# A change to a kernel

A Trainium2 kernel in raw Bass. Each change is traced through the code before it is run; then its result is given, and at the end why.

## The inputs

From the reference program:

~~~python
kernel_name = 'mk_recurrent_d1_jaxref_r8_94d95e'
~~~

The reference program's inputs, by name, type and shape:

~~~text
L0_attn_x: float32 [4, 512, 256]
L0_attn_Wq: float32 [256, 2048]
L0_attn_Wk: float32 [256, 512]
L0_attn_Wv: float32 [256, 512]
L0_attn_Wo: float32 [2048, 256]
L0_ffn_gate_w: float32 [16, 256]
L0_ffn_w_gate_up: float32 [16, 256, 352]
L0_ffn_w_down: float32 [16, 176, 256]
L0_ffn_shared_gate_up: float32 [256, 704]
L0_ffn_shared_down: float32 [352, 256]
~~~

## The kernel

This version passes the check below. Parts that the changes do not touch are left out, as marked.

~~~python
from contextlib import ExitStack
import concourse.bass as bass
from concourse import mybir
F32 = mybir.dt.float32
F16 = mybir.dt.float16
BF16 = mybir.dt.bfloat16
U32 = mybir.dt.uint32
ACT = mybir.ActivationFunctionType
ALU = mybir.AluOpType
AX = mybir.AxisListType
P = 128
B, S, D = 4, 512, 256
KC = D // P
TOK = B * S
NT = TOK // P
QT = S // P
NH, NKV, DH = 16, 4, 128
GH = NH // NKV
NG = B * NKV
E_ROUTED, INTER, TOP_K = 16, 176, 2
E_SHARED = 2
HC = INTER // 2
GU = 2 * INTER
WG, WD = KC * GU, 2 * D
WE = WG + WD
SHARED_ROWS = [min(P, E_SHARED * INTER - c * P) for c in range(-(-E_SHARED * INTER // P))]
SHARED_WG = E_SHARED * WG
SHARED_W = SHARED_WG + len(SHARED_ROWS) * D
assert SHARED_W <= E_SHARED * WE and len(SHARED_ROWS) <= 4 and SHARED_ROWS[:-1] == [P] * (len(SHARED_ROWS) - 1)
R_TILES = (TOP_K * TOK + E_ROUTED * (P - 1)) // P
E_GROUPS = -(-R_TILES // 4)
DX = D + 2
SH_STEPS = E_SHARED * NT
SH_FIRST = 20
SH_TILES = SH_FIRST // E_SHARED
ROUTED_END = SH_FIRST + R_TILES
STEPS = SH_STEPS + R_TILES
FILLS = 4
FILL_TILES = -(-R_TILES // FILLS)
SKIP = R_TILES % E_SHARED
# ... lines 41 to 49 stand in the diff
SCORE_UNITS = [[(3, 0)], [(2, 0), (0, 384)], [(1, 0)]]
PT_UNITS = [[(0, 0)], [(1, 0), (3, 384)], [(2, 0)]]
PT_AT = {0: 0, 1: 512, 3: 896, 2: 1024}
PT_UNIT_COLS = [(0, 512), (512, 512), (1024, 256)]
P_AT = [0, 128, 384, 768]
PCOLS = 1280
ITEMS_PROLOGUE = ["q0", "k", "q1", "q2", "q3"]
ITEMS_FIRST = ["q0", "v", "x10", "q1", "x11", "x20", "k", "x21", "x30", "q2", "q3", "x31"]
ITEMS_LOGITS = ["q0", "v", "g0", "q1", "o0", "g1", "k", "o1", "g2", "q2", "o2", "q3", "o3", "g3"]
ITEMS_RANK = ["q0", "v", "rank", "q1", "o0", "k", "o1", "q2", "o2", "q3", "o3"]
ITEMS_TILE = ["q0", "v", "q1", "o0", "k", "o1", "q2", "o2", "q3", "o3", "tile"]
ITEMS_LOOP = ["q0", "v", "q1", "o0", "k", "o1", "q2", "o2", "q3", "o3"]
ITEMS_LAST = ["v", "o0", "o1", "o2", "o3"]
ITEMS_EPILOGUE = ["o0", "o1", "o2", "o3"]
X_AT = [["x10"], ["x11", "x20"], ["x21", "x30"], ["x31"]]
SCATTER_FROM, LOOP_FROM, LATE = 6, 7, NG - 2
assert 2 * (LATE - SCATTER_FROM) == NT
ROT = ["q0", "q1", "k", "q2", "q3"]
ROT_BUF = {"q0": 0, "q1": 1, "q2": 0, "k": 2, "q3": 1}
ROT_BUF_PROLOGUE = {**ROT_BUF, "q2": 2}
EARLY_ITEMS = [ITEMS_FIRST, ITEMS_LOGITS, ITEMS_LOOP, ITEMS_LOOP, ITEMS_RANK, ITEMS_LOOP, ITEMS_TILE]
WEIGHTS_AT = {(0, 1): 4, (0, 3): 5, (1, 1): 6, (1, 3): 7, (2, 1): 8, (3, 3): 9}
WEIGHTS_HI_AT = {(0, 0): 4, (0, 2): 5, (1, 0): 6, (1, 2): 7, (2, 0): 8, (3, 1): 9}
WEIGHTS_BY = [4, 6, 8, 9, 10, 10, 10]
class Round:
    def __init__(self, i, kind="loop"):
        self.i, self.kind = i, kind
        self.first, self.last, self.prologue = kind == "first", kind == "last", kind == "prologue"
        self.early = i if isinstance(i, int) and 0 <= i < LOOP_FROM else None
        self.late = kind == "late"
# ... lines 80 to 107 left out
class Step:
    def __init__(self, n, like):
        self.n, self.like = n, like
        self.gu = like < STEPS
        self.t = self.projects(1)
        self.y = self.projects(LAG)
        self.after = like - ROUTED_END - FIRST_PAIR if like >= ROUTED_END else -GROUPS
    def projects(self, back):
        m = self.like - back
        return 0 <= m < STEPS and (self.routed(back) or self.place(back) % E_SHARED == E_SHARED - 1)
    def layers(self, back):
        if self.routed(back):
            return self.n - (back + SH_FIRST - SH_TILES - 1)
        m = self.like - back
        return (m + 1) // E_SHARED if m < SH_FIRST else SH_TILES + R_TILES + (m + 1 - ROUTED_END) // E_SHARED
    def parity(self, back):
        m = self.like - back
        return (m - SH_FIRST + SH_TILES + 1 if self.routed(back) else self.layers(back)) % 2
    def routed(self, back=0):
        return SH_FIRST <= self.like - back < ROUTED_END
    def tile(self, back=0):
        if self.routed(back):
            return self.n - (back + SH_FIRST)
        return (self.n - back if self.like - back < SH_FIRST else self.n - (back + R_TILES)) // E_SHARED
    def place(self, back=0):
        m = self.like - back
        return m + SKIP if m >= ROUTED_END else m
    def pair(self, back):
        return self.place(back) % 4 - (E_SHARED - 1)
    def ring(self, of, back=0):
        return (self.like - back) % of
def ffn_steps(step):
    for n in range(STEPS):
        step(Step(n, n))
    for n in range(STEPS, STEPS + LAG):
        step(Step(n, n))
def build(nc, x, wq, wk, wv, wo, gate_t, w_gate_up, w_down, shared_gu, shared_down, rope, ident, mask, iota, tri, rows, digits, out):
    with ExitStack() as ctx:
# ... lines 146 to 149 left out
        ident_f = sb("ident_f", [P, P], F32)
# ... lines 151 to 159 left out
        row_id = sb("row_id", [P, TOP_K * NT + FILL_TILES], F32)
# ... lines 161 to 176 left out
        sel_both = sb("sel", [P, TOP_K, NT, E_ROUTED], F32)
        sel = [sel_both[:, n] for n in range(TOP_K)]
        sel_b = sb("sel_b", [P, NT * E_ROUTED], BF16)
        prob = sb("prob", [P, NT, E_ROUTED], F32)
        pick_both = sb("pick", [P, TOP_K, NT, E_ROUTED], F32)
        pick = [pick_both[:, n] for n in range(TOP_K)]
        zsum = sb("zsum", [P, NT], F32)
        weight = sb("weight", [P, TOP_K, NT], F32)
# ... lines 185 to 191 left out
        rows_out = compare[:, 0:TOP_K * DX].rearrange("p (n d) -> p n d", d=DX)
        rows_hi = rows_out[:, :, 0:D // 2].bitcast(F16)
        rows_lo = rows_out[:, :, D // 2:D].bitcast(BF16)
        slot_now = sb("slot_now", [P, TOP_K], U32)
        slot_to = sb("slot_to", [P, NT, TOP_K], F32)
        tags = sb("tags", [P, NT, TOP_K, 2], F32)
# ... lines 198 to 201 left out
        before = sb("before", [P, E_ROUTED], F32)
# ... lines 203 to 233 left out
        taken[0] = 0
        expert_at = carve(E_ROUTED * WE, F32)
        expert_s = [expert_at.bitcast(F16), expert_at.bitcast(BF16)]
        xT_from = taken[0]
        xT = [split(KC * P) for _ in range(4)]
        xT_all = [arena[:, xT_from + r * KC * P:xT_from + (r + 1) * KC * P].bitcast(BF16) for r in range(4)]
        ys = carve(4 * D, F32).rearrange("p (r d) -> p r d", r=4)
        sg = carve(2 * INTER, F32).rearrange("p (r n) -> p r n", r=2)
        hid = carve(4 * INTER, F32)
        hT = [w.rearrange("p (r n) -> p r n", r=4) for w in split(4 * 2 * P)]
        hT_flat = [w.rearrange("p r n -> p (r n)") for w in hT]
        AHEAD = early_free // WE
        ROT_FROM = rot_from // WE
        GATED = STEPS + LAG - ROUTED_END - FIRST_PAIR - 1
        assert GATED >= EARLY_GROUPS
        HI_STEPS = [5 * n // 3 for n in range(E_ROUTED - AHEAD)]
        assert HI_STEPS[-1] < SH_FIRST
        nmax = sb("nmax", [P, 2, QT], F32)
        waited = sb("waited", [P, 2, len(SCORE_UNITS)], F32)
        rsum = sb("rsum", [P, 2, QT], F32)
        rinv = sb("rinv", [P, 2, QT], F32)
        x_back = stage[:, 0:NT * D].rearrange("p (t d) -> p t d", d=D)
        back = expert_at[:, 0:NT * TOP_K * D].rearrange("p (t k d) -> p t k d", t=NT, k=TOP_K)
        xs_dram = nc.dram_tensor("xs_dram", (R_TILES * P, DX), F32).ap()
        ys_dram = nc.dram_tensor("ys_dram", ((TOP_K * NT + R_TILES) * P, D), F32).ap()
        bank = [ctx.enter_context(nc.psum_tensor(f"bank{n}", [P, 512], F32)) for n in range(8)]
        score_bank, pt_bank, o_bank, misc_bank = bank[0:3], bank[3:5], bank[5], bank[6:8]
        gu_bank, hT_bank, y_bank = bank[0:2], bank[2:4], bank[4:6]
# ... lines 262 to 267 stand in the diff
        w_hi, w_lo = sem("w_hi"), sem("w_lo")
        var_ready, rooted = sem("var_ready"), sem("rooted")
        gate_lo, scaled, xn_first, xn_ready, xnT_ps, xnT_hi, xnT_lo = sem("gate_lo"), sem("scaled"), sem("xn_first"), sem("xn_ready"), sem("xnT_ps"), sem("xnT_hi"), sem("xnT_lo")
        rt, topped, rt_shift, rt_exp, rt_sum = sem("rt"), sem("topped"), sem("rt_shift"), sem("rt_exp"), sem("rt_sum")
        indexed, picked, differ, selected, chosen, weighed, tagged = (
            sem("indexed"), sem("picked"), sem("differ"), sem("selected"), sem("chosen"), sem("weighed"), sem("tagged"))
        scanned, ranked, held_ready, over_ready, tiles_known, offset_ready, slotted, to_sum = (
            sem("scanned"), sem("ranked"), sem("held_ready"), sem("over_ready"), sem("tiles_known"), sem("offset_ready"), sem("slotted"), sem("to_sum"))
        copied, placed, rows_written = sem("copied"), sem("placed"), sem("rows_written")
        slots_ready, tile_known = sem("slots_ready"), sem("tile_known")
        rows_ready, rows_split, scattered, rows_known = sem("rows_ready"), sem("rows_split"), sem("scattered"), sem("rows_known")
        meta_in = sem("meta_in")
        scores, maxed, exped, inverted, normed = sem("scores"), sem("maxed"), sem("exped"), sem("inverted"), sem("normed")
        pt_ps, pt_hi, pt_lo = sem("pt_ps"), sem("pt_hi"), sem("pt_lo")
        pv, o_hi, o_lo = sem("pv"), sem("o_hi"), sem("o_lo")
        misc_ps, misc_free = sem("misc_ps"), sem("misc_free")
        rot_add, rot_hi, rot_lo, v_hi = sem("rot_add"), sem("rot_hi"), sem("rot_lo"), sem("v_hi")
        shared_in, shared_hi, shared_w = sem("shared_in"), sem("shared_hi"), sem("shared_w")
        expert_in = [sem(f"expert_in{n}") for n in range(ERING)]
        expert_hi, expert_low = sem("expert_hi"), sem("expert_low")
        xs_in = [sem(f"xs_in{n}") for n in range(4)]
        ys_out = [sem(f"ys_out{n}") for n in range(4)]
        ys_ready = sem("ys_ready")
        gu_ps, silued, hidden, hT_ps, hT_hi, hT_lo, down_ps, y_done = (
            sem("gu_ps"), sem("silued"), sem("hidden"), sem("hT_ps"), sem("hT_hi"), sem("hT_lo"), sem("down_ps"), sem("y_done"))
        back_in = [sem(f"back_in{n}") for n in range(GROUPS)]
        x_again, late_sum, late_out = sem("x_again"), sem("late_sum"), sem("late_out")
        pair_sum, ffn_sum, gate_act, gated, summed, stored = sem("pair_sum"), sem("ffn_sum"), sem("gate_act"), sem("gated"), sem("summed"), sem("stored")
        PASSES = ((0, 0), (0, 1), (1, 0))
        W_CHUNKS = ["k", "q0", "v", "q1", "q2", "o0", "q3", "o1", "o2", "o3"]
        N_CHUNKS = len(W_CHUNKS)
        W_FIRST = 4
        def w_split(n):
            name = W_CHUNKS[n]
            dst = {"k": wkv_s, "v": wkv_s, "q": wq_s, "o": wo_s}[name[0]]
            at = {"k": 0, "v": 1}[name] if len(name) == 1 else int(name[1])
            return [t[:, at * SCOLS:(at + 1) * SCOLS] for t in dst]
        def w_stage(n):
            return stage[:, n % NSTG * SCOLS:(n % NSTG + 1) * SCOLS]
        X_TILES = (slice(0, QT), slice(QT, 2 * QT), slice(2 * QT, NT))
        LN_TILES = (slice(0, QT), slice(QT, NT))
        SCATTERED = 16 * TOP_K * NT
        fill = s_sb[:, 0:FILL_TILES * DX].rearrange("p (t d) -> p t d", d=DX)
        def o_cols(rd, j):
            return bass.ds(((rd.i + (j < 0)) % 2) * (GH * S) + j % GH * S, S)
        SHARED_AT = (ERING - E_SHARED) * WE
        def shared_parts(half):
            middle, full = SHARED_W // 2, SHARED_W - D
            parts = ((P, 0, middle),) if half == 0 else ((P, middle, full), (SHARED_ROWS[-1], full, SHARED_W))
            return [(slice(0, rows_), slice(a, b), slice(SHARED_AT + a, SHARED_AT + b)) for rows_, a, b in parts]
        def expert_parts(e):
            st, at = e % ERING * WE, 2 * e * WE
            for rows_, a, b in ((slice(0, P), 0, WG), (slice(0, HC), WG, WE)):
                yield stage[rows_, st + a:st + b], expert_s[0][rows_, at + a:at + b], expert_s[1][rows_, at + WE + a:at + WE + b]
        TE = [P, NT, E_ROUTED]
        EM = [P, E_ROUTED, E_ROUTED]
# ... lines 324 to 333 stand in the diff
                return [(slice(0, HC), slice(at, at + 2 * P), slice(0, 2 * P))]
            at, full = st.pair(1) * 2 * P, (len(SHARED_ROWS) - 1) * P
            return [(slice(0, P), slice(at, at + full), slice(0, full)),
                    (slice(0, SHARED_ROWS[-1]), slice(at + full, at + full + P), slice(full, full + P))]
        block = ctx.enter_context(nc.Block())
        @block.sync
        def _(sp):
            x_t, x_at = x.rearrange("b (t p) d -> p (b t) d", p=P), x_sb.rearrange("p (t d) -> p t d", d=D)
            def load_weights(n):
                name = W_CHUNKS[n]
                if name[0] == "o":
                    host = wo[int(name[1]) * GH * DH:(int(name[1]) + 1) * GH * DH, :].rearrange("(h p) n -> p h n", p=P)
                else:
                    host = {"k": wk, "v": wv, "q": wq}[name[0]].rearrange("(c p) n -> p c n", p=P)
                    if name[0] == "q":
                        host = host[:, :, int(name[1]) * GH * DH:(int(name[1]) + 1) * GH * DH]
                if n >= NSTG:
                    sp.wait_ge(w_lo, n - NSTG + 1)
                sp.dma_start(w_stage(n).rearrange("p (c n) -> p c n", n=host.shape[2]), host).then_inc(stage_in[n % NSTG], 16)
            def load_x(g):
                sp.dma_start(x_at[:, X_TILES[g]], x_t[:, X_TILES[g]]).then_inc(x_in[g], 16)
            load_x(0)
            sp.dma_start(ident_f[:], ident).then_inc(ident_in, 16)
            load_weights(0)
            load_weights(1)
            load_x(1)
            load_x(2)
            sp.dma_start(tab[:], rope.rearrange("a p s -> p a s")).then_inc(tab_in, 16)
            for n in range(2, W_FIRST):
                load_weights(n)
            for dst, host in ((mask_f, mask), (tri_f, tri), (iota_f[:], iota), (row_id[:], rows), (digit[:], digits)):
                sp.dma_start(dst, host).then_inc(const_in, 16)
            for n in range(W_FIRST, N_CHUNKS):
                load_weights(n)
            sp.wait_ge(filled, 1)
            xs_tiles = xs_dram.rearrange("(t p) d -> p t d", p=P)
            for c in range(FILLS):
                n = min(FILL_TILES, R_TILES - c * FILL_TILES)
                sp.dma_start(xs_tiles[:, c * FILL_TILES:c * FILL_TILES + n], fill[:, 0:n]).then_inc(fill_out, 16)
            sp.wait_ge(w_lo, N_CHUNKS)
            for half in range(E_SHARED):
                for c in range(KC):
                    at = SHARED_AT + half * WG + c * GU
                    sp.dma_start(stage[:, at:at + GU].rearrange("p (w n) -> p w n", w=2),
# ... lines 378 to 380 left out
            sp.dma_start(stage[:, at:at + full * D].rearrange("p (c n) -> p c n", c=full),
                         shared_down[0:full * P, :].rearrange("(c p) n -> p c n", p=P)).then_inc(shared_in, 16)
            sp.dma_start(stage[0:SHARED_ROWS[-1], at + full * D:at + (full + 1) * D], shared_down[full * P:, :]).then_inc(shared_in, 16)
            for e in range(E_ROUTED):
                if e == ERING - E_SHARED:
                    sp.wait_ge(shared_w, 2)
                if e >= ERING:
                    sp.wait_ge(expert_low, e - ERING + 1)
                at = e % ERING * WE
                sp.dma_start(stage[:, at:at + WG].rearrange("p (c n) -> p c n", c=KC),
                             w_gate_up[e].rearrange("(c p) n -> p c n", p=P)).then_inc(expert_in[e % ERING], 16)
                sp.dma_start(stage[0:HC, at + WG:at + WE].rearrange("p (c n) -> p c n", c=2),
                             w_down[e].rearrange("(c p) n -> p c n", p=HC)).then_inc(expert_in[e % ERING], 16)
                if e == ERING - 1:
                    sp.wait_ge(scattered, SCATTERED)
                    sp.dma_start(meta[:], xs_tiles[:, :, D:DX]).then_inc(meta_in, 16)
            def load_rows(m, k):
                host = xs_dram[bass.ds(m * P, P), 0:D].bitcast(BF16)
                sp.dma_start_transpose(xT_all[k].rearrange("p (c t) -> p c t", t=P), host).then_inc(xs_in[k], 16)
            sp.wait_ge(misc_free, ATTENTION_ITEMS)
            for m in range(4):
                load_rows(m, m)
            for m in range(4, R_TILES):
                sp.wait_ge(gu_ps, SH_FIRST + m - 3)
                load_rows(m, m % 4)
            sp.wait_ge(expert_low, E_ROUTED)
            sp.dma_start(x_back, x_t).then_inc(x_again, 16)
            sp.wait_ge(down_ps, SH_TILES + R_TILES)
            for n in range(4):
                sp.wait_ge(ys_out[n], 16 * ((R_TILES + 3 - n) // 4))
            ys_t = ys_dram[0:TOP_K * TOK, :].rearrange("(t p k) d -> p t k d", p=P, k=TOP_K)
            for g in range(GROUPS):
# ... lines 413 to 426 stand in the diff
            pool.memset(ones_b[:], 1.0).then_inc(zeroed, 1)
            pool.memset(mask_b[:, 0:S - P], 0.0).then_inc(mask_zero, 1)
            def weights_lo(n):
                hi, lo = w_split(n)
                pool.wait_ge(w_hi, n + 1)
                pool.tensor_tensor(lo, w_stage(n), hi, ALU.subtract).then_inc(w_lo, 1)
            for n in range(W_FIRST - 1):
                weights_lo(n)
            def rotate_sum(name, item):
                buf = ROT_BUF[name]
                pool.wait_ge(misc_free, item)
                pool.tensor_tensor(rot_a[buf], rot_a[buf], rot_b[buf], ALU.add).then_inc(rot_add, 1)
            def rotate_lo(name, count, bufs=ROT_BUF):
                buf = bufs[name]
                dst = kT[1] if name == "k" else qT[1][:, int(name[1]) * S:(int(name[1]) + 1) * S]
                hi = kT[0] if name == "k" else qT[0][:, int(name[1]) * S:(int(name[1]) + 1) * S]
                pool.wait_ge(rot_hi, count)
                pool.tensor_tensor(dst, rot_a[buf], hi, ALU.subtract).then_inc(rot_lo, 1)
            def divide(h, par):
                pool.wait_ge(inverted, h + 1)
                for qt in range(QT):
                    pr = probs[par][:, P_AT[qt]:P_AT[qt] + (qt + 1) * P]
                    ins = pool.tensor_tensor(pr, pr, rinv[:, par, qt:qt + 1].to_broadcast([P, (qt + 1) * P]), ALU.mult)
                ins.then_inc(normed, 1)
            rotate_lo("q0", PROLOGUE.rot("q0"))
            rotate_lo("k", PROLOGUE.rot("k"))
            rotate_sum("q1", PROLOGUE.item("q1"))
            rotate_lo("q1", PROLOGUE.rot("q1"))
# ... lines 455 to 458 left out
            pool.tensor_copy(fill[:, :, D + 1], row_id[:, TOP_K * NT:TOP_K * NT + FILL_TILES]).then_inc(filled, 1)
# ... lines 460 to 469 left out
            def rows_low(t):
                token = xn[:, bass.ds(t * D, D)].rearrange("p (o d) -> p o d", o=1).to_broadcast([P, TOP_K, D])
                pool.tensor_tensor(rows_lo, token, rows_hi, ALU.subtract).then_inc(rows_split, 1)
            def scatter(halves=range(TOP_K)):
# ... lines 474 to 479 left out
            def choose():
# ... lines 481 to 483 left out
                for n in range(TOP_K):
# ... lines 485 to 489 left out
            def weigh():
                pool.wait_ge(rt_exp, 1)
                for n in range(TOP_K):
                    ins = pool.tensor_tensor(pick[n], sel[n], prob[:], ALU.mult)
# ... lines 494 to 499 left out
            def tag():
                pool.wait_ge(rt_sum, 2)
                for n in range(TOP_K):
                    pool.tensor_tensor(tags[:, :, n, 0], weight[:, n, :], zsum[:], ALU.mult)
# ... lines 504 to 506 left out
                pool.tensor_scalar(steps128[:], iota_f[:, 0:E_ROUTED], float(P), None, ALU.mult)
# ... lines 508 to 513 left out
            def slots():
# ... lines 515 to 517 left out
                pool.tensor_scalar(offset[:], offset[:], float(P), None, ALU.mult).then_inc(offset_ready, 1)
# ... lines 519 to 523 left out
                for n in range(TOP_K):
                    ins = pool.tensor_tensor(pick[n], sel[n], slot[:], ALU.mult)
                ins.then_inc(to_sum, 1)
            def ahead_of_division(rd, j):
                if j == 1 and rd.late:
                    shared_lo(0)
                if j == 3 and rd.late:
# ... lines 531 to 586 left out
            round_(Round(LATE, "late"))
# ... lines 588 to 595 left out
            def add_pair(g):
                t = ffn_rows(g)
                pool.wait_ge(back_in[g], 16)
                pool.tensor_tensor(back[:, t, 0, :], back[:, t, 0, :], back[:, t, 1, :], ALU.add).then_inc(pair_sum, 1)
            def add_x(g):
                s = s_sb[:, ffn_cols(g)].rearrange("p (t d) -> p t d", d=D)
                if g == 0:
                    pool.wait_ge(x_again, 16)
                pool.wait_ge(gated, g + 1)
                pool.tensor_tensor(s, s, x_back[:, ffn_rows(g), :], ALU.add).then_inc(summed, 1)
            for g in range(EARLY_GROUPS):
                add_pair(g)
            for g in range(EARLY_GROUPS):
                add_x(g)
        @block.scalar
        def _(act):
# ... lines 612 to 639 left out
            act.copy(ident_b[:], ident_f[:]).then_inc(const_cast, 1)
# ... lines 641 to 663 left out
            def set_out(t):
                act.wait_ge(tagged, 1)
                act.wait_ge(slots_ready, 1)
                if not isinstance(t, int) or t > 0:
                    act.wait_ge(scattered, t * (16 * TOP_K))
                act.copy(rows_hi, xn[:, bass.ds(t * D, D)].rearrange("p (o d) -> p o d", o=1).to_broadcast([P, TOP_K, D]))
# ... lines 670 to 702 left out
            def round_(rd):
                for j in range(GH - 1):
# ... lines 705 to 710 left out
                    if j == 0:
# ... lines 712 to 725 left out
                        if rd.late:
# ... lines 727 to 741 left out
                    if rd.late and j == 1:
# ... lines 743 to 766 left out
            round_(Round(LATE, "late"))
# ... lines 768 to 771 left out
            def step(st):
                n = st.n
                if st.gu:
                    act.wait_ge(gu_ps, n + 1)
                    act.activation(sg[:, st.ring(2), :], gu_bank[st.ring(2)][:, 0:INTER], ACT.Silu).then_inc(silued, 1)
                if st.t:
                    act.wait_ge(hT_ps, st.layers(1))
                    for rows_, to, at in hidden_parts(st):
                        ins = act.copy(hT_flat[0][rows_, to], hT_bank[st.parity(1)][rows_, at])
                    ins.then_inc(hT_hi, 1)
                if st.y and st.routed(LAG):
                    m = st.tile(LAG)
                    act.wait_ge(down_ps, st.layers(LAG))
                    if st.like - LAG - SH_FIRST >= 4:
                        act.wait_ge(ys_out[st.ring(4, LAG)], stored_rows(st))
                    act.activation(ys[:, st.ring(4, LAG), :], y_bank[st.parity(LAG)][:, 0:D], ACT.Copy,
                                   scale=meta[:, bass.ds(m, 1), 0]).then_inc(ys_ready, 1)
                if st.like == SH_FIRST - 2:
                    act.wait_ge(meta_in, 16)
                    act.copy(row_u[:], meta[:, :, 1]).then_inc(rows_known, 1)
                if st.like in HI_STEPS:
                    expert_hi_part(HI_STEPS.index(st.like) + AHEAD)
                if 0 <= st.after - 1 < EARLY_GROUPS:
                    gate(st.after - 1)
            def gate(g):
                if g < EARLY_GROUPS:
                    act.wait_ge(ffn_sum, g + 1)
                    if g > 0:
                        act.wait_ge(gated, g)
# ... lines 801 to 813 stand in the diff
            chain = [0]
            def then(ins):
                chain[0] += 1
                ins.then_inc(rt, 1)
                dve.wait_ge(rt, chain[0])
            dve.wait_ge(const_cast, 1)
            dve.tensor_tensor(gate_s[1][:], gate_f[:].rearrange("p c e -> p (c e)"), gate_s[0][:], ALU.subtract).then_inc(gate_lo, 1)
            def statistics(g):
                dve.wait_ge(x_in[g], 16)
                for t in range(NT)[X_TILES[g]]:
                    ins = dve.bn_stats(stats[:, t, :], x_sb[:, t * D:(t + 1) * D])
                then(ins)
            def variances(g):
                for t in range(NT)[LN_TILES[g]]:
                    ins = dve.bn_aggr(mv[:, t, :], stats[:, t, :])
                then(ins)
                dve.tensor_scalar(var[:, LN_TILES[g]], mv[:, LN_TILES[g], 1], EPS, None, ALU.add).then_inc(var_ready, 1)
            def invert_roots(g):
                t = LN_TILES[g]
                v, r, inv = var[:, t], root[:, t], rstd[:, t]
                dve.wait_ge(rooted, g + 1)
                then(dve.reciprocal(inv, r))
                then(dve.tensor_tensor(r, inv, inv, ALU.mult))
                then(dve.tensor_tensor(r, r, v, ALU.mult))
                then(dve.tensor_scalar(r, r, -0.5, 1.5, ALU.mult, ALU.add))
                then(dve.tensor_tensor(inv, inv, r, ALU.mult))
            def normalise_first():
                for t in range(QT):
                    dve.tensor_scalar(xn_t[:, t, :], x_sb[:, t * D:(t + 1) * D], mv[:, t, 0:1], rstd[:, t:t + 1],
                                      ALU.subtract, ALU.mult).then_inc(xn_first, 1)
            def shifts():
                t = LN_TILES[1]
                then(dve.tensor_tensor(shift[:, t], mv[:, t, 0], rstd[:, t], ALU.mult))
                dve.tensor_scalar(shift[:, t], shift[:, t], -1.0, None, ALU.mult).then_inc(scaled, 1)
# ... lines 848 to 880 left out
            def sum_weights():
                dve.wait_ge(weighed, 1)
                for n in range(TOP_K):
# ... lines 884 to 896 left out
            def place(part):
                if part == 0:
                    dve.wait_ge(over_ready, 1)
                    dve.tensor_scalar(over, over, 0.0, None, ALU.is_gt).then_inc(placed, 1)
                if part == 1:
                    dve.wait_ge(placed, 1)
                    dve.tensor_reduce(tiles[:], over, AX.X, ALU.add).then_inc(placed, 1)
                if part == 2:
                    dve.wait_ge(placed, 2)
                    dve.tensor_tensor_scan(tiles_to[:], tiles[:], tiles[:], 0.0, ALU.add, ALU.max).then_inc(tiles_known, 1)
                if part == 3:
                    dve.wait_ge(to_sum, 1)
                    for n in range(TOP_K):
                        ins = dve.tensor_reduce(slot_to[:, :, n], pick[n], AX.X, ALU.add)
                    ins.then_inc(slots_ready, 1)
            def tile_experts(part):
                if part == 0:
# ... lines 914 to 916 left out
                if part == 1:
                    dve.wait_ge(placed, 3)
                    dve.tensor_reduce(tile_e[:], before[:], AX.X, ALU.add).then_inc(placed, 1)
                if part == 2:
# ... lines 921 to 925 left out
            def rotate_products(name, item, bank_n, freed, inverted_head=None, bufs=ROT_BUF):
# ... lines 927 to 931 left out
                dve.tensor_tensor(rot_a[buf], ps[:], tab[:, cos, :], ALU.mult)
# ... lines 933 to 935 left out
                dve.tensor_tensor(rot_b[buf][0:half, :], ps[half:DH, :], tab[half:DH, sin, :], ALU.mult)
                dve.tensor_tensor(rot_b[buf][half:DH, :], ps[0:half, :], tab[0:half, sin, :], ALU.mult).then_inc(misc_free, 1)
# ... lines 938 to 1072 left out
                rope("q3", None if rd.last else (rd.head(GH), 0))
                probs_lo(rd.head(3), 3, (2,))
                if rd.first:
                    x_items_lo(rd, X_AT[3])
                else:
                    add_projection(rd, 3)
                if rd.early == 1:
                    logits(rd, 3)
                if rd.early == 6:
                    tile_groups(rd)
            round_(Round(0, "first"))
            for n in range(1, LOOP_FROM):
                round_(Round(n, "pair" if n == SCATTER_FROM else "loop"))
            with dve.Fori(LOOP_FROM, LATE) as i:
                round_(Round(i, "pair"))
            round_(Round(LATE, "late"))
            round_(Round(NG - 1, "last"))
            output_lo(EPILOGUE, -1)
            for q in range(QT):
                add_projection(EPILOGUE, q)
            def add_shared(g):
                t = ffn_rows(g)
                y = y_sb[:, ffn_cols(g)].rearrange("p (t d) -> p t d", d=D)
                dve.wait_ge(y_done, (g + 1) * BACK)
                dve.wait_ge(pair_sum, g + 1)
                dve.tensor_tensor(y, y, back[:, t, 0, :], ALU.add).then_inc(ffn_sum, 1)
            def multiply(g):
                s = s_sb[:, ffn_cols(g)]
# ... lines 1101 to 1107 stand in the diff
                dve.wait_ge(gated, g + 1)
                dve.tensor_tensor(s, s, x_back[:, ffn_rows(g), :], ALU.add).then_inc(late_out, 1)
            def end_parts(n):
                if 0 <= n < EARLY_GROUPS:
                    add_shared(n)
                if 0 <= n - 2 < EARLY_GROUPS:
                    multiply(n - 2)
            def step(st):
                n = st.n
                if st.gu:
                    dve.wait_ge(silued, n + 1)
                    dve.tensor_tensor(hid[:, st.place() % 4 * INTER:(st.place() % 4 + 1) * INTER], gu_bank[st.ring(2)][:, INTER:GU], sg[:, st.ring(2), :], ALU.mult).then_inc(hidden, 1)
                if st.t:
                    dve.wait_ge(hT_hi, st.layers(1))
                    for rows_, to, at in hidden_parts(st):
                        ins = dve.tensor_tensor(hT_flat[1][rows_, to], hT_bank[st.parity(1)][rows_, at], hT_flat[0][rows_, to], ALU.subtract)
                    ins.then_inc(hT_lo, 1)
                if st.y and st.like - LAG < SH_FIRST:
                    d = st.tile(LAG)
                    dve.wait_ge(rows_split, d + 1)
                    dve.wait_ge(down_ps, st.layers(LAG))
                    dve.tensor_copy(y_sb[:, d * D:(d + 1) * D], y_bank[st.parity(LAG)][:, 0:D]).then_inc(y_done, 1)
# ... lines 1130 to 1139 stand in the diff
                for q in range(QT):
                    ins = pe.transpose(ps[:, q * P:(q + 1) * P], xn_t[:, b * QT + q, c * P:(c + 1) * P], ident_f[:])
                return ins
            def transpose_x_items(rd, items):
                for name in items:
                    b, c = int(name[1]), int(name[2])
                    pe.wait_ge(xn_ready, b)
                    pe.wait_ge(misc_free, rd.item(name) - 2)
                    transpose_xn(b, c, misc_bank[rd.bank(name)]).then_inc(misc_ps, 1)
            pe.wait_ge(ident_in, 16)
            for q in range(QT):
                pe.wait_ge(xn_first, q + 1)
                for c in range(KC):
                    ins = pe.transpose(xnT_bank[c][:, q * P:(q + 1) * P], xn_t[:, q, c * P:(c + 1) * P], ident_f[:])
                    if q == QT - 1:
                        ins.then_inc(xnT_ps, 1)
            def router(rd, b):
                pe.wait_ge(gate_lo, 1)
                pe.wait_ge(misc_free, rd.item(f"g{b}") - 2)
                ps = misc_bank[rd.bank(f"g{b}")]
                for q in range(QT):
                    at = b * S + q * P
                    for c in range(KC):
                        for n, (a, m) in enumerate(PASSES):
                            ins = pe.matmul(ps[:, q * E_ROUTED:(q + 1) * E_ROUTED], xnT[a][:, c * TOK + at:c * TOK + at + P],
                                            gate_s[m][:, c * E_ROUTED:(c + 1) * E_ROUTED],
                                            start=(c == 0 and n == 0), stop=(c == KC - 1 and n == 2))
                ins.then_inc(misc_ps, 1)
# ... lines 1168 to 1180 left out
            def project(rd, name):
# ... lines 1182 to 1190 left out
                for c in range(KC):
                    for n, (a, m) in enumerate(PASSES):
# ... lines 1193 to 1195 left out
            def project_values(rd):
# ... lines 1197 to 1202 left out
                for q in range(QT):
                    for c in range(KC):
                        for n, (a, m) in enumerate(PASSES):
# ... lines 1206 to 1209 left out
            def score(h, j, queries, keys, reuse):
# ... lines 1211 to 1213 left out
                for u, unit in enumerate(SCORE_UNITS):
                    if reuse:
                        pe.wait_ge(exped, h * 3 + u - 2)
                    for qt, col in unit:
                        n_k = (qt + 1) * P
                        for n, (a, m) in enumerate(PASSES):
# ... lines 1220 to 1222 left out
            def transpose_probs(h, j, units, first):
                for u in units:
# ... lines 1225 to 1228 left out
                    for kt, col in PT_UNITS[u]:
                        for qt in range(kt, QT):
                            ins = pe.transpose(pt_bank[(3 * j + u) % 2][:, col + (qt - kt) * P:col + (qt - kt + 1) * P],
                                               probs[j % 2][:, P_AT[qt] + kt * P:P_AT[qt] + (kt + 1) * P], ident_f[:])
                    ins.then_inc(pt_ps, 1)
            def weigh_values(rd, j):
# ... lines 1235 to 1239 left out
                for kt in (0, 1, 3, 2):
# ... lines 1241 to 1243 left out
                    for n, (a, m) in enumerate(PASSES):
# ... lines 1245 to 1247 left out
            def project_out(rd, q):
# ... lines 1249 to 1253 left out
                for j in range(GH):
                    if rd is EPILOGUE and j == GH - 1:
                        pe.wait_ge(o_lo, rd.i * GH)
                    for n, (a, m) in enumerate(PASSES):
# ... lines 1258 to 1322 left out
            round_(Round(LATE, "late"))
# ... lines 1324 to 1328 left out
            def load_experts(st):
                experts[0] = pe.value_load(group_u[0:1, bass.ds(st.tile() // GROUP, 1)], min_val=0, max_val=E_ROUTED ** (GROUP + LAG) - 1)
            def weights(st, back=0):
                if st.routed(back):
                    k = st.ring(GROUP, back)
                    before = st.routed(st.ring(GROUP)) and k > st.ring(GROUP)
                    e = experts[0] // E_ROUTED ** (k + LAG - (GROUP if before else 0)) % E_ROUTED
                    return [w[:, bass.ds(e * (2 * WE) + n * WE, WE)] for n, w in enumerate(expert_s)]
                return shared_s
            def step(st):
                n = st.n
                if st.like == SH_FIRST:
# ... lines 1341 to 1343 left out
                if st.gu:
                    gu = gu_bank[st.ring(2)][:, 0:GU]
                    if st.like == 0:
                        pe.wait_ge(shared_w, 2)
                    if st.like >= 2:
                        pe.wait_ge(hidden, n - 1)
                    if st.routed():
                        if st.like == SH_FIRST:
                            pe.wait_ge(expert_low, E_ROUTED)
                        pe.wait_ge(xs_in[st.ring(4)], (st.tile() - st.ring(4)) * 4 + 16)
                        tokens, chunk = xT[st.ring(4)], P
                    else:
                        tokens, chunk = [w[:, st.tile() * P:TOK + (st.tile() + 1) * P] for w in xnT], TOK
                    w, half = weights(st), 0 if st.routed() else st.place() % E_SHARED
                    for c in range(KC):
                        for p, (a, b) in enumerate(PASSES):
                            ins = pe.matmul(gu, tokens[a][:, c * chunk:c * chunk + P], w[b][:, half * WG + c * GU:half * WG + (c + 1) * GU],
                                            start=(c == 0 and p == 0), stop=(c == KC - 1 and p == 2))
                    ins.then_inc(gu_ps, 1)
                if st.t:
                    pe.wait_ge(hidden, n)
                    if st.like > 2 * E_SHARED:
                        pe.wait_ge(hT_lo, st.layers(1) - 2)
                    at = (st.ring(4, 1) if st.routed(1) else st.pair(1)) * INTER
                    for c, rows_ in enumerate((HC, HC) if st.routed(1) else SHARED_ROWS):
                        ins = pe.transpose(hT_bank[st.parity(1)][0:rows_, c * P:(c + 1) * P], hid[:, at:at + rows_], ident_f[:])
                        at += rows_
                    ins.then_inc(hT_ps, 1)
                if st.y:
                    w = weights(st, LAG)
                    if st.routed(LAG) and not st.routed(LAG + 2):
                        pe.wait_ge(y_done, SH_TILES - 1 + st.like - LAG - SH_FIRST)
                    elif st.routed(LAG):
                        pe.wait_ge(ys_ready, st.tile(LAG) - 1)
                    elif st.like - LAG >= ROUTED_END:
                        if st.tile(LAG) < SH_TILES + 2 * BACK:
                            pe.wait_ge(ys_ready, R_TILES - 1 + (st.tile(LAG) - SH_TILES) // BACK)
# ... lines 1381 to 1387 stand in the diff
                    pe.wait_ge(hT_hi, st.layers(LAG))
                    for p, (a, b) in enumerate(PASSES):
                        if p == 2:
                            pe.wait_ge(hT_lo, st.layers(LAG))
                        for c, rows_ in enumerate(chunks):
                            ins = pe.matmul(y, hT_flat[a][0:rows_, at + c * P:at + (c + 1) * P],
                                            w[b][0:rows_, down + c * D:down + (c + 1) * D],
                                            start=(c == 0 and p == 0 and not joins), stop=(c == len(chunks) - 1 and p == 2 and not late))
# ... lines 1396 to 1408 stand in the diff
def kernel(**inputs):
    import numpy as np
    import concourse.bacc as bacc
    from concourse.bass_utils import run_bass_kernel_spmd
    pos = np.arange(S, dtype=np.float32)
    half = DH // 2
    inv_freq = (1.0 / 10000.0 ** (np.arange(half, dtype=np.float32) / np.float32(half))).astype(np.float32)
    freqs = np.outer(pos, inv_freq).astype(np.float32)
    cos = np.cos(np.concatenate([freqs, freqs], -1)).astype(np.float64)
    sin = np.sin(np.concatenate([freqs, freqs], -1)).astype(np.float64)
    scale = (pos.astype(np.float64) + 32.0) / 64.0
    xs = np.stack([np.repeat(scale[:, None], half, 1), np.repeat(1.0 / scale[:, None], half, 1)], -1).reshape(S, DH)
    sgn = np.concatenate([-np.ones(half), np.ones(half)])
    qs, ks = xs / np.sqrt(DH), 1.0 / xs
    tables = [cos * qs, np.roll(sin * sgn * qs, -half, 1), cos * ks, np.roll(sin * sgn * ks, -half, 1)]
    rope = np.ascontiguousarray(np.stack([t.T for t in tables]).astype(np.float32))
    token = np.arange(NT)[None, None] * P + np.arange(P)[:, None, None]
    rows = (TOP_K * token + np.arange(TOP_K)[None, :, None]).reshape(P, TOP_K * NT)
    empty = TOP_K * TOK + np.arange(FILL_TILES)[None] * P + np.arange(P)[:, None]
    rows = np.concatenate([rows, empty], 1).astype(np.float32)
    tile, group = np.arange(P)[:, None], np.arange(E_GROUPS)[None]
    place = tile - GROUP * group + LAG
    digits = np.where((place >= 0) & (place < GROUP + LAG) & (tile < R_TILES), float(E_ROUTED) ** np.clip(place, 0, GROUP + LAG - 1), 0.0)
    arrays = {
        "x": inputs["L0_attn_x"], "wq": inputs["L0_attn_Wq"], "wk": inputs["L0_attn_Wk"], "wv": inputs["L0_attn_Wv"],
        "wo": inputs["L0_attn_Wo"], "gate_t": np.asarray(inputs["L0_ffn_gate_w"]).T, "w_gate_up": inputs["L0_ffn_w_gate_up"],
        "w_down": inputs["L0_ffn_w_down"], "shared_gu": inputs["L0_ffn_shared_gate_up"], "shared_down": inputs["L0_ffn_shared_down"],
        "rope": rope, "ident": np.eye(P, dtype=np.float32),
        "mask": np.where(np.tril(np.ones((P, P), bool)), 0.0, -1e30).astype(np.float32),
# ... lines 1438 to 1442 left out
    aps = [nc.dram_tensor(n, a.shape, mybir.dt.from_np(a.dtype), kind="ExternalInput").ap() for n, a in arrays.items()]
    aps.append(nc.dram_tensor("out", (B, S, D), F32, kind="ExternalOutput").ap())
    build(nc, *aps)
    return run_bass_kernel_spmd(nc, [arrays], core_ids=[0]).results[0]["out"]
~~~

## The check

Each version is built for the chip and then run in the instruction-level simulator with its race detector on. The run must end, and the outputs must be finite and agree with the reference within bounds. A version can fail by a data race, a semaphore race, a deadlock, NaN or inf, wrong values, a read of memory that it has not written, or a refusal by the build. The simulator fills memory that was never written with NaN and refuses most reads of bytes that still belong to an earlier tile.

## Change 1, to the kernel above

~~~diff
--- before.py
+++ after.py
@@ -41,9 +41,11 @@
 GROUP = 4
 BACK = 2
 GROUPS = NT // BACK
-FIRST_PAIR = 6
+FIRST_PAIR = 7
 EARLY_GROUPS = SH_TILES // BACK
 assert SH_TILES % BACK == 0
+PARTS = [slice(g * BACK, (g + 1) * BACK) for g in range(GROUPS - 1)] + [slice(t, t + 1) for t in range(NT - BACK, NT)]
+EARLY_PARTS = EARLY_GROUPS
 LAG = 2
 assert E_ROUTED ** (GROUP + LAG) <= 2 ** 24
 EPS = 1e-5
@@ -262,6 +264,9 @@
         xnT_bank = bank[6:8]
         late_bank = [y_bank[(SH_TILES + R_TILES + 1) % 2], y_bank[(SH_TILES + R_TILES) % 2], bank[6]]
         gate_bank = [bank[7]] * EARLY_GROUPS + late_bank
+        gate_bank.append(gu_bank[STEPS % 2])
+        def gate_cols(part):
+            return gate_bank[part][:, 0:(PARTS[part].stop - PARTS[part].start) * D]
         x_in, ident_in, const_in, tab_in, gate_in = [sem("x_in0"), sem("x_in1"), sem("x_in2")], sem("ident_in"), sem("const_in"), sem("tab_in"), sem("gate_in")
         stage_in = [sem(f"stage_in{n}") for n in range(NSTG)]
         const_cast, zeroed, filled, fill_out, mask_zero = sem("const_cast"), sem("zeroed"), sem("filled"), sem("fill_out"), sem("mask_zero")
@@ -324,10 +329,10 @@
         over = compare[:, 0:E_ROUTED * E_ROUTED].rearrange("p (e m) -> p e m", m=E_ROUTED)
         def over_t(ap):
             return ap.rearrange("p (o e) -> p o e", o=1).to_broadcast(TE)
-        def ffn_cols(g):
-            return slice(g * BACK * D, (g + 1) * BACK * D)
-        def ffn_rows(g):
-            return slice(g * BACK, (g + 1) * BACK)
+        def ffn_cols(part):
+            return slice(PARTS[part].start * D, PARTS[part].stop * D)
+        def ffn_rows(part):
+            return PARTS[part]
         def hidden_parts(st):
             if st.routed(1):
                 at = st.ring(4, 1) * 2 * P
@@ -413,14 +418,13 @@
                 t = slice(g * BACK, (g + 1) * BACK)
                 sp.dma_start(back[:, t], ys_t[:, t]).then_inc(back_in[g], 16)
             out_t = out.rearrange("b (t p) d -> p (b t) d", p=P)
-            for g in range(GROUPS):
+            for g, t in enumerate(PARTS):
                 if g < EARLY_GROUPS:
                     sp.wait_ge(summed, g + 1)
                 else:
                     sp.wait_ge(late_out, g - EARLY_GROUPS + 1)
-                t = slice(g * BACK, (g + 1) * BACK)
                 sp.dma_start(out_t[:, t], s_sb[:, t.start * D:t.stop * D].rearrange("p (t d) -> p t d", d=D)).then_inc(stored, 16)
-            sp.wait_ge(stored, 16 * GROUPS)
+            sp.wait_ge(stored, 16 * len(PARTS))
         @block.gpsimd
         def _(pool):
             pool.memset(s_sb[:], 0.0).then_inc(zeroed, 1)
@@ -801,13 +805,13 @@
                     y = y_sb[:, ffn_cols(g)]
                 else:
                     act.wait_ge(late_sum, g - EARLY_GROUPS + 1)
-                    y = gate_bank[g][:]
-                act.activation(gate_bank[g][:], y, ACT.Silu).then_inc(gate_act, 1)
+                    y = gate_cols(g)
+                act.activation(gate_cols(g), y, ACT.Silu).then_inc(gate_act, 1)
             def stored_rows(st):
                 m = st.tile(LAG)
                 return (m - st.ring(4, LAG)) * 4
             ffn_steps(step)
-            for g in range(EARLY_GROUPS, GROUPS):
+            for g in range(EARLY_GROUPS, len(PARTS)):
                 gate(g)
         @block.vector
         def _(dve):
@@ -1101,7 +1105,7 @@
                 if g == 0:
                     dve.wait_ge(misc_free, ATTENTION_ITEMS)
                 dve.wait_ge(gate_act, g + 1)
-                dve.tensor_tensor(s, gate_bank[g][:], s, ALU.mult).then_inc(gated, 1)
+                dve.tensor_tensor(s, gate_cols(g), s, ALU.mult).then_inc(gated, 1)
             def add_x(g):
                 s = s_sb[:, ffn_cols(g)].rearrange("p (t d) -> p t d", d=D)
                 dve.wait_ge(x_again, 16)
@@ -1130,10 +1134,12 @@
                 end_parts(st.after)
             ffn_steps(step)
             multiply(EARLY_GROUPS)
-            for g in range(EARLY_GROUPS + 1, GROUPS):
+            multiply(EARLY_GROUPS + 1)
+            add_x(EARLY_GROUPS)
+            add_x(EARLY_GROUPS + 1)
+            for g in range(EARLY_GROUPS + 2, len(PARTS)):
                 multiply(g)
-                add_x(g - 1)
-            add_x(GROUPS - 1)
+                add_x(g)
         @block.tensor
         def _(pe):
             def transpose_xn(b, c, ps):
@@ -1381,7 +1387,7 @@
                     elif st.tile(LAG) >= 2:
                         pe.wait_ge(y_done, st.tile(LAG) - 1)
                     late = st.like - LAG >= ROUTED_END
-                    joins = late and st.tile(LAG) % BACK > 0
+                    joins = late and st.tile(LAG) % BACK > 0 and st.tile(LAG) < NT - 1
                     y = late_cols(st.tile(LAG)) if late else y_bank[st.parity(LAG)][:, 0:D]
                     at = (st.ring(4, LAG) if st.routed(LAG) else st.pair(LAG)) * 2 * P
                     chunks, down = ((HC, HC), WG) if st.routed(LAG) else (SHARED_ROWS, SHARED_WG)
@@ -1396,13 +1402,16 @@
                     ins.then_inc(down_ps, 1)
                 if STEPS - 1 <= st.like:
                     add_routed(EARLY_GROUPS + st.like - STEPS + 1)
+                if st.like == STEPS + LAG - 1:
+                    add_routed(len(PARTS) - 1)
             def late_cols(t):
-                g = t // BACK
-                return gate_bank[g][:, t % BACK * D:(t % BACK + 1) * D]
+                if t == NT - 1:
+                    return gate_cols(len(PARTS) - 1)
+                return gate_bank[t // BACK][:, t % BACK * D:(t % BACK + 1) * D]
             def add_routed(g):
-                pe.wait_ge(back_in[g], 16)
+                pe.wait_ge(back_in[PARTS[g].start // BACK], 16)
                 for k in range(TOP_K):
-                    ins = pe.matmul(gate_bank[g][:].rearrange("p (t d) -> p t d", d=D), ident_f[:], back[:, ffn_rows(g), k, :],
+                    ins = pe.matmul(gate_cols(g).rearrange("p (t d) -> p t d", d=D), ident_f[:], back[:, ffn_rows(g), k, :],
                                     start=False, stop=(k == TOP_K - 1))
                 ins.then_inc(late_sum, 1)
             ffn_steps(step)
~~~

### Trace

1. The diff in order.
 - Constants: `FIRST_PAIR` 6 to 7; `PARTS` and `EARLY_PARTS` are new.
 - Banks: `gate_bank` gains `gu_bank[STEPS % 2]`; `gate_cols(part)` is new.
 - `ffn_cols` and `ffn_rows` index `PARTS`.
 - SP: output DMAs run over `PARTS`, on `summed`, `late_out`, `stored`.
 - ACT: `gate` uses `gate_cols`; the tail loop runs to `len(PARTS)`; `late_sum`, `gate_act`.
 - DVE: `multiply` uses `gate_cols`; the tail order changes; `gated`, `late_out`.
 - PE: `joins` excludes tile 15; `late_cols`, `add_routed` and one extra `add_routed` call; `back_in`, `late_sum`.

2. Constants. NT = 16, R_TILES = (4096 + 2032)//128 = 47, SH_FIRST = 20, ROUTED_END = 67, STEPS = 79, and steps run 0..80. GROUPS = 8, EARLY_GROUPS = 5. `PARTS` is (0,2), (2,4) ... (12,14), then (14,15), (15,16), so 9 parts. They cover 0..16 once. All names used in its line are defined above it. `EARLY_PARTS` is not read in the printed lines. `GATED` = 79+2-67-7-1 = 6, so `assert GATED >= EARLY_GROUPS` holds.

3. Does `FIRST_PAIR = 7` drop an early part? `after` = like - 74, reaching 6 at step 80. `add_shared` runs for after 0..4, `multiply(n - 2)` for after 2..6 giving 0..4, and ACT's `gate(st.after - 1)` for after 1..5 giving 0..4. All five are issued inside the steps, and the tail starts at `multiply(EARLY_GROUPS)`. Nothing is lost.

4. Could the shift make a wait cycle? ACT at step 76 (after 2) runs gate(1), which waits `gated` 1. DVE issues multiply(0) in step 76, waiting `gate_act` 1 from ACT's step 75. DVE's earlier work in step 76 needs `silued` 77, issued before gate(1) in ACT's step. At step 79 gate(4) waits `gated` 4, from DVE multiply(3) in step 79, which waits `gate_act` 4 from ACT step 78. DVE `add_shared` needs `pair_sum`, from Pool, from `back_in`, from SP after `down_ps` 57. The 57th layer is m = 66, issued at step 68, before step 74. No cycle closes.

5. Banks. `late_bank` is `y_bank[58 % 2]` = bank 4, `y_bank[57 % 2]` = bank 5, and bank 6. The appended entry is `gu_bank[79 % 2]` = bank 1. Parts 5, 6 use all 512 columns of banks 4, 5; part 7 uses columns 0:256 of bank 6; part 8 uses columns 0:256 of bank 1. Parts 0..4 use 512 columns of bank 7, as the old `[:]` did.

6. When is bank 1 last used before part 8? `gu_bank[st.ring(2)]` is bank 1 at step 77 and bank 0 at step 78. Its readers are ACT's Silu and DVE's `hid` product at step 77. Late projections are at m = 68, 70, ..., 78 (place odd), tiles 10..15, issued at steps 70, 72, ..., 80. Tile 15 writes bank 1 at step 80. At step 79 `st.t` is true (m = 78), so PE executes `pe.wait_ge(hidden, n)` with 79. `hidden` rises once per gu step, so 79 means every product is done, including step 77's at 78. That product itself waited on `silued` 78, which places ACT's read before it. No read of bank 1 can meet the write.

7. Accumulation flags. Tile 14 at step 78: `st.tile(LAG) % BACK` is 0, so start is true on bank 6. Tile 15: 1 > 0 but `15 < NT - 1` is false, so start is true on bank 1. The Trainium skill's PSUM page says a `first_mm` clears the bits of the whole 2 KiB bank in the written quadrants. Does that wipe an open group? Bank 1 held only the finished step-77 gu group, and bank 6 now holds only tile 14. Tiles 11 and 13 still join, into columns 256:512 of banks 4 and 5 after one start there. Within tile 15, start is on c = 0, p = 0 only; later passes accumulate.

8. `add_routed`. The old calls at likes 78, 79, 80 are parts 5, 6, 7; the new call at 80 is part 8. Tiles 10 and 11 (steps 70, 72) precede part 5, tiles 12 and 13 (74, 76) precede part 6, tile 14 (78) precedes part 7, and tile 15 (step 80, emitted above the call) precedes part 8. Matmuls complete in program order by the skill's TensorE page. With start=False they add onto columns whose bits the down matmuls set. Output is [128,1,256] against `back[:, 14:15, k, :]`, also [128,1,256]; all are fp32 within one bank.

9. Index of `back_in`: parts 5, 6 start at 10, 12, giving 5 and 6. Part 7 is 14//2 = 7, part 8 is 15//2 = 7. SP still loads `back` in eight groups, and group 7 holds tiles 14 and 15. Repeating a wait at 16 is harmless. Without the change index 8 would be out of range; with it none is. Pool's `add_pair` touches only groups 0..4, so the raw two halves remain for parts 5..8.

10. ACT tail. gate(5..8) waits `late_sum` 1, 2, 3, 4; PE increments four times in that order. After `late_sum` 3, ACT works in bank 6 while PE may be on bank 1: different banks. After `late_sum` 4 PE has finished with bank 1. Parts 5 and 6 in banks 4 and 5 have no later PE writer. ACT runs in place, with fp32 operands.
 DVE's part in bank 1 waits `gate_act` 9. ACT emits five early and four late increments, total 9.

11. DVE tail. multiply(5), multiply(6), add_x(5), add_x(6), multiply(7), add_x(7), multiply(8), add_x(8). `gated` is 6, 7, 8, 9 after each multiply, and add_x(g) waits `gated, g + 1`, at most the value already issued. The read-after-write on `s` is therefore guarded even on one engine. Could DVE collide with ACT in a bank? DVE reads bank 6 after `gate_act` 8, when ACT moves to bank 1. Different banks again. For parts 7 and 8 the slices are [P,256] on both operands of the product and [P,1,256] for `x_back`.

12. SP output. Parts 5..8 wait `late_out` 1..4; DVE gives four, in part order. Nine DMAs add 144 to `stored`, and the final wait is `16 * len(PARTS)` = 144. That shared semaphore is waited on only at its full total, so partial increments cannot satisfy it. Destination slices are disjoint and cover all 16 tiles.

13. Tile 14's own first write to bank 6 has no `ys_ready` wait, since `14 < SH_TILES + 2 * BACK` is false. Bank 6 is not a y bank; its last users are the attention items. SP's row loads wait on `misc_free, ATTENTION_ITEMS`, and PE's routed work waits on `xs_in` from them, so that use ended long before step 78. For bank 1 step 6 already gives the order.

14. Weighing. Counts agree for `late_sum` (4), `gate_act` (9), `gated` (9), `late_out` (4) and `stored` (144). The riskiest new access is tile 15's matmul into bank 1, and `pe.wait_ge(hidden, n)` at step 79 closes it. Hidden uses of `GATED` or `FIRST_PAIR` in omitted lines remain the residual risk. The forecast is a pass.

Verdict before the run: it passes the check (chance of passing: 91 in 100).

### Result

The version passed the check. It also gave the right result on a Trainium2 chip.

## Why change 1 passed

A near version failed with a data race:

~~~text
PsumBankConflict: PSUM bank conflict (core 0): Activation READ(bank6) and the earlier PE WRITE(bank6) both use PSUM bank 6, partitions 0-31, and nothing orders them: the earlier instruction is PE instruction #4989 and engine Activation is only synchronized with PE instructions through #4987.
Prior Instruction I-12422 :  PE Matmult out=[dt.float32@bank6_set+256:[[512, 128], [1, 256]]] in=[dt.float32@arena_set+7936:[[25600, 128], [1, 256]], dt.float32@ident_f_set:[[128, 128], [1, 128]]] start_tensor_calc=False stop_tensor_calc=True tile_size=(128, 128) tile_position=(0, 0)  update:S[late_sum]++1
[cut]
~~~

From that version to this one:

~~~diff
--- before.py
+++ after.py
@@ -265,7 +265,7 @@
         late_bank = [y_bank[(SH_TILES + R_TILES + 1) % 2], y_bank[(SH_TILES + R_TILES) % 2], bank[6]]
         gate_bank = [bank[7]] * EARLY_GROUPS + late_bank
+        gate_bank.append(gu_bank[STEPS % 2])
         def gate_cols(part):
-            t = PARTS[part]
-            return gate_bank[t.start // BACK][:, t.start % BACK * D:(t.start % BACK + t.stop - t.start) * D]
+            return gate_bank[part][:, 0:(PARTS[part].stop - PARTS[part].start) * D]
         x_in, ident_in, const_in, tab_in, gate_in = [sem("x_in0"), sem("x_in1"), sem("x_in2")], sem("ident_in"), sem("const_in"), sem("tab_in"), sem("gate_in")
         stage_in = [sem(f"stage_in{n}") for n in range(NSTG)]
@@ -1388,5 +1388,5 @@
                         pe.wait_ge(y_done, st.tile(LAG) - 1)
                     late = st.like - LAG >= ROUTED_END
-                    joins = late and st.tile(LAG) % BACK > 0
+                    joins = late and st.tile(LAG) % BACK > 0 and st.tile(LAG) < NT - 1
                     y = late_cols(st.tile(LAG)) if late else y_bank[st.parity(LAG)][:, 0:D]
                     at = (st.ring(4, LAG) if st.routed(LAG) else st.pair(LAG)) * 2 * P
@@ -1406,11 +1406,12 @@
                     add_routed(len(PARTS) - 1)
             def late_cols(t):
-                g = t // BACK
-                return gate_bank[g][:, t % BACK * D:(t % BACK + 1) * D]
+                if t == NT - 1:
+                    return gate_cols(len(PARTS) - 1)
+                return gate_bank[t // BACK][:, t % BACK * D:(t % BACK + 1) * D]
             def add_routed(g):
                 pe.wait_ge(back_in[PARTS[g].start // BACK], 16)
                 for k in range(TOP_K):
                     ins = pe.matmul(gate_cols(g).rearrange("p (t d) -> p t d", d=D), ident_f[:], back[:, ffn_rows(g), k, :],
-                                    start=False, stop=(k == TOP_K - 1 and PARTS[g].stop % BACK == 0))
+                                    start=False, stop=(k == TOP_K - 1))
                 ins.then_inc(late_sum, 1)
             ffn_steps(step)
~~~

The easiest place to break is the split of the last pair. ACT starts `gate(7)` once `late_sum` reaches 3, while PE may still be adding `back` for part 8. The line that keeps this safe is `gate_bank.append(gu_bank[STEPS % 2])`: part 7 is in bank 6 and part 8 in bank 1. `late_cols` sends tile 15 there. The `joins` term lets its first matmul start that bank afresh. Bank 1's step-77 readers are finished, because PE waits `hidden` 79 at step 79.

The near version's `gate_cols` put part 8 in bank 6, columns 256:512. Its message shows a PE write at `bank6_set+256` that updates `late_sum`, against an Activation read of bank 6 ordered only through PE #4987. The writer, #4989, is the last matmul of part 8. The reader is likely `gate(7)`, since the message is cut before naming it.

The deciding rule is that two engines must be ordered per bank and quadrant, even at disjoint columns. It comes from the Trainium skill's PSUM page, and the message agrees. That page gives `PSUM_COLLISION` on the chip for such a pair; the near version on a chip is not run.

The trace in hindsight. The forecast was right. Step 10 decided it: after `late_sum` 3, ACT is in bank 6 while PE may be in bank 1, which is the overlap that the near version had within one bank. Steps 6 and 7 close the reuse of bank 1 and the fresh start of tile 15. Step 14 ranks tile 15's write into bank 1 as the riskiest access; the near run shows that the ACT read beside PE's last additions was the live risk, and step 10 had closed it. Its doubt about `GATED` and `FIRST_PAIR` in left-out lines is settled for the simulator by the pass, and the chip gave the right result.

To carry over. When a PSUM accumulation is split so that one engine reads the first part while PE still adds to the second, check that the parts lie in different banks. For a part moved to another bank, check that its first matmul starts that bank and that the bank's earlier readers are waited for.
